# A change to a kernel

A Trainium2 kernel in raw Bass. Each change is traced through the code before it is run; then its result is given, and at the end why.

## The inputs

The reference program's inputs, by name, type and shape:

~~~text
x: float32 [8, 128, 128]
ctx_1024: float32 [8, 77, 128]
mask_Bx1xSxS2_bk1: bool [8, 1, 128, 77]
L0_xattn_Wq: float32 [128, 128]
L0_xattn_bq: float32 [128]
L0_xattn_Wk: float32 [128, 128]
L0_xattn_bk: float32 [128]
L0_xattn_Wv: float32 [128, 128]
L0_xattn_bv: float32 [128]
L0_xattn_Wo: float32 [128, 128]
L0_xattn_bo: float32 [128]
L0_ffn_Wg: float32 [8, 128]
L0_ffn_W1: float32 [8, 512, 128]
L0_ffn_b1: float32 [8, 512]
L0_ffn_Wo: float32 [128, 256]
L0_ffn_bo: float32 [128]
L1_xattn_ln_gamma: float32 [128]
L1_xattn_ln_beta: float32 [128]
L1_xattn_w_q: float32 [128, 1024]
L1_xattn_w_kv: float32 [128, 2048]
L1_xattn_w_out: float32 [1024, 128]
L1_xattn_b_out: float32 [128]
L1_xattn_gate: float32 [1]
L1_ffn_router_w: float32 [128, 16]
L1_ffn_gate_w: float32 [16, 128, 64]
L1_ffn_up_w: float32 [16, 128, 64]
L1_ffn_down_w: float32 [16, 64, 128]
L1_ffn_shared_gate_w: float32 [128, 128]
L1_ffn_shared_up_w: float32 [128, 128]
L1_ffn_shared_down_w: float32 [128, 128]
~~~

## The kernel

This version passes the check below. Parts that the changes do not touch are left out, as marked.

~~~python
from contextlib import ExitStack
import concourse.bass as bass
from concourse import mybir
B, S, D, K, H = 8, 128, 128, 77, 16
HK = H * K
KC = (HK + 127) // 128
KLAST = HK - 128 * (KC - 1)
HD = D // H
KEYS = 128 // H
OW = HD + 1
NK = B * K
NKH = NK // 2
E0, F0 = 8, 256
EP = 4
E1, F1, FS = 16, 64, 128
EI = E1 * F1
IC = (EI + FS) // 128
HEADS = [(0, 5), (5, 10), (10, 16)]
CHUNKS = [(0, 4), (4, 8), (8, 10)]
PT_BANKS_A, PT_BANKS = (3, 4, 3), (3, 4, 7)
START_A, START_B, START_C, START_D = 0, B + .5, 2 * B + 1, 3 * B + 2.5
ICHUNKS = [(0, 4), (4, 8), (8, 9)]
WIDE = 2 * EI + 2 * FS + E1
WPIECE = WIDE // B
EPS, EPS_TOP = 1e-5, 1e-9
MASKED = -1e15
BIG = 3.0e38
RC = (NK + 127) // 128
def context_rows(c):
    return min(128, NK - 128 * c)
def segments(c):
    out, row = [], 0
    while row < context_rows(c):
        tile, key = divmod(128 * c + row, K)
        n = min(K - key, context_rows(c) - row)
        out.append((tile, key, row, n))
        row += n
    return out
def rows_of(c):
    return 128 if c < KC - 1 else KLAST
class Tile:
    def __init__(self, n, odd):
        self.n, self.odd = n, odd
    def back(self, k):
        return Tile(self.n - k, (self.odd + k) % 2)
    def pairs(self, per):
        return (self.n - self.odd) * (per // 2)
    def live(self):
        return not isinstance(self.n, int) or 0 <= self.n < B
def steps(eng, lag, step):
    first = max(2, lag + lag % 2)
    for n in range(first):
        step(Tile(n, n % 2))
    with eng.Fori(0, (B - first) // 2) as i:
        for odd in range(2):
            step(Tile(i * 2 + (first + odd), odd))
    for n in range(B, B + lag):
        step(Tile(n, n % 2))
class Phase:
    def __init__(self, start, ahead, lag, step, before=None):
        self.start, self.ahead, self.lag, self.step, self.before = start, ahead, lag, step, before
        self.first = max(2, lag + lag % 2)
    def slot(self, n):
        return self.start + n - self.ahead
    def part(self, numbers):
        for n in numbers:
            for at in self.step(Tile(n, n % 2)):
                yield self.slot(n) + at
    def loop(self, eng):
        with eng.Fori(0, (B - self.first) // 2) as i:
            for odd in range(2):
                for _ in self.step(Tile(i * 2 + (self.first + odd), odd)):
                    pass
def beside(tail, head):
    a, b = next(tail, None), next(head, None)
    while a is not None or b is not None:
        if b is None or (a is not None and a <= b):
            a = next(tail, None)
        else:
            b = next(head, None)
def joined(eng, phases):
    tail, end = iter(()), 0
    for phase in phases:
        while phase.slot(phase.first) < end:
            phase.first += 2
        if phase.before:
            phase.before()
        beside(tail, phase.part(range(phase.first)))
        phase.loop(eng)
        tail, end = phase.part(range(B, B + phase.lag)), phase.slot(B + phase.lag)
    beside(tail, iter(()))
def wait(eng, sem, value):
    if not isinstance(value, int) or value > 0:
        eng.wait_ge(sem, value)
class Chain:
    def __init__(self, eng, sem, per):
        self.eng, self.sem, self.per = eng, sem, per
    def made(self, ins):
        ins.then_inc(self.sem, 1)
    def need(self, t, k):
        self.eng.wait_ge(self.sem, t.n * self.per + k)
def build(nc, x, ctx_t, mask, w0, bv, cols, rows, w1, b1, wg, wo0, wq, wk, wv, wout, gate, gu, rsh, down,
          ident, hmask, vmask, out):
    f32, f32r, bf16, u8 = mybir.dt.float32, mybir.dt.float32r, mybir.dt.bfloat16, mybir.dt.uint8
    ALU, ACT, AX = mybir.AluOpType, mybir.ActivationFunctionType, mybir.AxisListType
    vw_dram = nc.dram_tensor("vw_scratch", [B, HK, D], f32, kind="Internal").ap()
    v_dram = nc.dram_tensor("v_scratch", [B, K, D], f32, kind="Internal").ap()
    with ExitStack() as stack:
        def sb(name, shape, dt=f32, on=stack):
            return on.enter_context(nc.sbuf_tensor(name, shape, dt))
        def sem(name):
            return stack.enter_context(nc.semaphore(name))
        bank = [stack.enter_context(nc.psum_tensor(f"bank{i}", [128, 512], f32)) for i in range(8)]
        xr = sb("xr", [128, B, D])
        rows_s = sb("rows_s", [128, 3, D])
        w0_s = sb("w0_s", [128, 4, D])
        wo0_s = sb("wo0_s", [128, 2, D])
        id_s = sb("id_s", [128, 2, 128])
# ... lines 119 to 121 left out
        bv_s = sb("bv_s", [1, D])
# ... lines 123 to 152 left out
            cols_s = sb("cols_s", [128, 4], on=early)
# ... lines 154 to 196 left out
        def loaded(eng, *which):
            for n in which:
                eng.wait_ge(load[n], 16)
# ... lines 200 to 211 left out
        a_pt, a_pt_done = sem("a_pt"), sem("a_pt_done")
# ... lines 213 to 233 left out
        c_bias0 = sem("c_bias0")
        c_pt, c_pt_done = sem("c_pt"), sem("c_pt_done")
        c_y, c_y_done, c_xh, c_xt, c_xt_done = sem("c_y"), sem("c_y_done"), sem("c_xh"), sem("c_xt"), sem("c_xt_done")
        c_chain, c_chain_y = sem("c_chain"), sem("c_chain_y")
        d_prep_hi, d_prep = sem("d_prep_hi"), sem("d_prep")
        d_sh, d_gu, d_tanh, d_tanh_sh, d_z, d_sh_done, d_mul = (
            sem("d_sh"), sem("d_gu"), sem("d_tanh"), sem("d_tanh_sh"), sem("d_z"), sem("d_sh_done"), sem("d_mul"))
        d_neg, d_exp, d_comb = sem("d_neg"), sem("d_exp"), sem("d_comb")
        d_it5, d_it6, d_it5_done, d_it6_done = sem("d_it5"), sem("d_it6"), sem("d_it5_done"), sem("d_it6_done")
        scores_max, d_lg_done, d_z1 = sem("scores_max"), sem("d_lg_done"), sem("d_z1")
        d_y, d_y_done, d_out, d_chain = sem("d_y"), sem("d_y_done"), [sem("d_out0"), sem("d_out1")], sem("d_chain")
        G_K, G_V, G_WQ, G_A, G_M, G_XT, G_Q, G_WG, G_B = 0, 2, 4, 6, 10, 14, 16, 18, 19
        N_B = 2 * H
        G_VW = G_B + N_B
        N_FIRST = G_VW + 4 * RC
        def stored_by(c):
            return 16 * sum(len(segments(i)) for i in range(c % 2, c + 1, 2))
        def columns(tensor, t, width):
            return tensor[:, bass.ds(t.n * width, width)]
        def tile_of(tensor, t):
            if isinstance(t.n, int):
                return tensor[:, t.n, :]
            return tensor[:, bass.ds(t.n, 1), :].rearrange("p o d -> p (o d)")
        block = stack.enter_context(nc.Block())
        @block.sync
        def _(sp):
            srcs = {"ctx": (ctx_s[:, :], ctx_t), "w0": (w0_s[:, :, :], w0), "wq": (wq_s[:, :], wq),
                    "wk": (wk_s[:, :, :], wk),
                    "gate": (gate_s[:, :], gate.broadcast_to([128, 1])), "wout": (wout_s[:, :, :], wout),
                    "wv": (wv_s[:, :, :], wv),
                    "wg": (wg_s[:, :], wg), "w1": (w1_s[:, :, :], w1), "b1": (b1_s[:, :], b1)}
            for n, (dst, src) in srcs.items():
                sp.dma_start(dst, src).then_inc(load[n], 16)
            whole = RC - 1
            for i in range(2):
                sp.wait_ge(first_done[(G_V + i) % 8], (G_V + i) // 8 + 1)
            v_flat = v_dram.rearrange("b k d -> (b k) d")
            sp.dma_start(v_flat[0:128 * whole].rearrange("(c p) d -> p c d", p=128),
                         v_rows[:, 0:whole, :]).then_inc(v_stored, 16)
            sp.dma_start(v_flat[128 * whole:NK], v_rows[0:context_rows(whole), whole, :]).then_inc(v_stored, 16)
            for c in range(RC):
                sp.wait_ge(vw_act, 2 * c + 2)
                sp.wait_ge(vw_dve, 2 * c + 2)
                for tile, key, row, n in segments(c):
                    dst = vw_dram[tile].rearrange("(h k) d -> k h d", h=H)[key:key + n]
                    sp.dma_start(dst, vws[row:row + n, c % 2, :, :].rearrange("k a (h d) -> k (a h) d", h=4)
                                 ).then_inc(vw_stored[c % 2], 16)
            def fetch_values(t):
                wait(sp, a_masked, (t.n - 1) * len(CHUNKS))
                for k in range(KEYS):
                    n = len(range(k, K, KEYS))
                    src = v_dram[bass.ds(t.n, 1), k:k + (n - 1) * KEYS + 1:KEYS, :]
                    sp.dma_start(vw[k * H:(k + 1) * H, t.odd, 0:n, :],
                                 src.broadcast_to([H, n, D])).then_inc(a_values[t.odd], 16)
            sp.wait_ge(v_stored, 32)
            steps(sp, 0, fetch_values)
            for c in (RC - 2, RC - 1):
                sp.wait_ge(vw_stored[c % 2], stored_by(c))
            sp.dma_start(wide_s[:, 0:2 * EI], gu).then_inc(load["gu"], 16)
            sp.dma_start(wide_s[:, 2 * EI:], rsh).then_inc(load["rsh"], 16)
            sp.dma_start(down_s[:, :, :], down).then_inc(load["down"], 16)
            def fetch(t):
                if isinstance(t.n, int):
                    sp.wait_ge(a_masked, B * len(CHUNKS))
                wait(sp, c_y, t.n - 1)
                src = vw_dram[bass.ds(t.n, 1), :, :]
                sp.dma_start(vw[:, t.odd, 0:KC - 1, :],
                             src[:, 0:128 * (KC - 1), :].rearrange("o (c p) d -> p (o c) d", p=128)
                             ).then_inc(c_vw[t.odd], 16)
                sp.dma_start(vw[0:KLAST, t.odd, KC - 1, :],
                             src[:, 128 * (KC - 1):HK, :].rearrange("o p d -> p (o d)")
                             ).then_inc(c_vw[t.odd], 16)
            steps(sp, 0, fetch)
            def result(t):
                sp.wait_ge(d_y_done, t.n + 1)
                sp.dma_start(out[bass.ds(t.n, 1), :, :].rearrange("o s d -> s (o d)"),
                             yb[:, t.odd, :]).then_inc(d_out[t.odd], 16)
            steps(sp, 0, result)
            for s in d_out:
                sp.wait_ge(s, 16 * (B // 2))
        @block.gpsimd
        def _(pool):
            ps = nc.gpsimd
            own = [0]
            def link(ins):
                own[0] += 1
                ins.then_inc(pool_first, 1)
                pool.wait_ge(pool_first, own[0])
# ... lines 322 to 325 left out
            def inverse_root(t, var_sem, scale_sem):
                pool.wait_ge(var_sem, t.n + 1)
                u = slice(t.odd, t.odd + 1)
                ps.tensor_tensor(scale[:, u], var[:, u], root[:, 0:1], ALU.pow).then_inc(scale_sem, 1)
# ... lines 330 to 345 left out
            for u in range(2):
                ps.tensor_copy(vbd[:, u, :, :].rearrange("p c (h o) -> p c h o", o=OW)[:, :, :, HD],
                               vmask_s[:, :].rearrange("p (h o) -> p h o", o=HD)[:, :, 0].unsqueeze(1)
                               .broadcast_to([128, KC, H])).then_inc(ones_done, 1)
            def step_a(ahead):
                yield 0
                if ahead.live():
                    wait(pool, a_scores, (ahead.n - 1) * 3)
                    ps.tensor_copy(lhs[:, ahead.odd, :], columns(q_t, ahead, S))
                    ps.tensor_tensor(kbd[:, ahead.odd, :].rearrange("p (h k) -> p h k", h=H),
                                     columns(k_t, ahead, K).unsqueeze(1).broadcast_to([128, H, K]),
                                     hmask_s[:, :].unsqueeze(2).broadcast_to([128, H, K]),
                                     ALU.mult).then_inc(a_prep, 1)
                yield 0.85
                if ahead.back(3).live():
                    inverse_root(ahead.back(3), a_var, a_scale)
                yield .9
                if ahead.live():
                    wait(pool, w1t_ready, ahead.n)
                    rows4 = w1_s[:, bass.ds(ahead.n * 4, 4), :]
                    ps.tensor_tensor(w1f[:, :, 0:D - 1], rows4[:, :, 0:D - 1],
                                     rows4[:, :, D - 1:D].broadcast_to([128, 4, D - 1]), ALU.subtract)
                    ps.tensor_copy(w1f[:, :, D - 1], b1_s[:, bass.ds(ahead.n * 4, 4)]).then_inc(w1_done, 1)
# ... lines 369 to 384 left out
            def before_b():
                for c in (RC - 2, RC - 1):
                    pool.wait_ge(vw_stored[c % 2], stored_by(c))
                pool.wait_ge(tanh_done, 1)
                ps.tensor_scalar(rows_s[:, 2, :], rows_s[:, 2, :], tanh_g[:, 0:1], None, ALU.mult).then_inc(c_bias0, 1)
            def before_c():
                loaded(pool, "gu", "rsh")
            def step_c(ahead):
# ... lines 393 to 398 left out
                if ahead.back(2).live():
                    q = ahead.back(2)
                    pool.wait_ge(c_rs, q.n + 1)
                    pq = p[:, q.odd, :].rearrange("p (h k) -> p h k", h=H)
                    ps.tensor_tensor(pq, pq, rinv[:, q.odd, :].unsqueeze(2).broadcast_to([128, H, K]),
                                     ALU.mult).then_inc(c_norm, 1)
                yield 0.7
                if ahead.back(4).live():
                    inverse_root(ahead.back(4), c_var, c_scale)
                yield 0.8
                if ahead.live():
                    pool.wait_ge(wide_act, ahead.n + 1)
                    ps.tensor_tensor(columns(wide_lo, ahead, WPIECE), columns(wide_s, ahead, WPIECE),
                                     columns(wide_hi, ahead, WPIECE).bitcast(f32), ALU.subtract).then_inc(wide_done, 1)
            def weigh(t, half):
                pool.wait_ge(d_z, t.n * 2 + half + 1)
                pool.wait_ge(d_comb, t.n + 1)
                if half == 0:
                    wait(pool, d_it6, t.n - 1)
                    wait(pool, d_it5, (t.n - 1) * 2)
                ps.tensor_tensor(
                    inter[:, t.odd, half * 512:(half + 1) * 512].rearrange("p (e f) -> p e f", f=F1),
                    z2[:, half, :].rearrange("p (e f) -> p e f", f=F1),
                    comb[:, t.odd, half * 8:half * 8 + 8].unsqueeze(2).broadcast_to([128, 8, F1]),
                    ALU.mult).then_inc(d_mul, 1)
            def step_d(t):
                yield 0.3
                if t.back(1).live():
                    weigh(t.back(1), 1)
                yield 0.7
                if t.live():
                    weigh(t, 0)
            joined(pool, [Phase(START_A, 1, 3, step_a), Phase(START_B, 0, 3, step_b, before_b),
                          Phase(START_C, 1, 4, step_c, before_c), Phase(START_D, 0, 1, step_d)])
        @block.scalar
        def _(act):
            ac = nc.scalar
            srcs = {"cols": (cols_s[:, :], cols), "bv": (bv_s[:, :], bv), "ident": (id_s[:, :, :], ident), "x": (xr[:, :, :], x), "rows": (rows_s[:, :, :], rows.unsqueeze(0).broadcast_to([128, 3, D])),
                    "mask": (mask_s[:, :, :], mask), "hmask": (hmask_s[:, :], hmask),
                    "vmask": (vmask_s[:, :], vmask), "wo0": (wo0_s[:, :, :], wo0)}
            for n, (dst, src) in srcs.items():
                act.dma_start(dst, src).then_inc(load[n], 16)
            def group(g):
                act.wait_ge(first_ready[g % 8], g // 8 + 1)
                return bank[g % 8]
            loaded(act, "ctx")
            ac.activation(ctx_hi[:, :], ctx_s[:, :], ACT.Copy).then_inc(ctx_split, 1)
            loaded(act, "cols")
            for i in range(2):
                g = G_K + i
                ac.activation(k_t[:, i * NKH:(i + 1) * NKH], group(g)[:, 0:NKH], ACT.Identity,
                              bias=cols_s[:, 1:2]).then_inc(first_done[g % 8], 1)
            for i in range(2):
                g = G_V + i
                c0, c1, n = (0, RC - 1, 128) if i == 0 else (RC - 1, RC, context_rows(RC - 1))
                ac.activation(v_rows[0:n, c0:c1, :],
                              group(g)[0:n, 0:(c1 - c0) * D].rearrange("p (c d) -> p c d", d=D),
                              ACT.Copy).then_inc(first_done[g % 8], 1)
            loaded(act, "ident")
            ac.activation(idb[:, :], id_s[:, 0, :], ACT.Copy).then_inc(consts_done, 1)
            def wq_group(i):
                g = G_WQ + i
                src = group(g)[:, :].rearrange("p (c d) -> p c d", c=4)
                for h in range(2):
                    half = slice(64 * h, 64 * h + 64)
                    last = ac.activation(pair_q[half, 4 * i:4 * i + 4, h, :], src[half, :, :], ACT.Copy)
                last.then_inc(first_done[g % 8], 1)
# ... lines 466 to 476 left out
            def high(g0, hi, i):
                ac.activation(hi[:, i * 512:(i + 1) * 512], group(g0 + i)[:, :], ACT.Copy).then_inc(hi_done, 1)
# ... lines 479 to 485 left out
            for i in range(2):
                g = G_Q + i
                ac.activation(q_t[:, i * 512:(i + 1) * 512], group(g)[:, :], ACT.Identity,
                              bias=cols_s[:, 0:1]).then_inc(first_done[g % 8], 1)
            g = G_WG
            ac.activation(wgt[:, :], group(g)[:, 0:E0], ACT.Copy).then_inc(first_done[g % 8], 1)
# ... lines 492 to 496 left out
            def value_rows(c, i):
                g, n = G_VW + 4 * c + i, context_rows(c)
                if i < 2 and c >= 2:
                    act.wait_ge(vw_stored[c % 2], stored_by(c - 2))
                ac.activation(vws[0:n, c % 2, i, :], group(g)[0:n, :], ACT.Copy).then_inc(vw_act, 1)
            for c in range(RC):
                value_rows(c, 0)
                value_rows(c, 2)
            def copy_probs(q, c, src, used, ready, done):
                c0, c1 = CHUNKS[c]
                if c == 0:
                    wait(act, used, q.n - 1)
                act.wait_ge(ready, q.n * 3 + c + 1)
                src = src[:, 0:(c1 - c0) * 128].rearrange("p (c q) -> p c q", q=128)
                if c < 2:
                    ins = ac.activation(pt[:, q.odd, c0:c1, :], src, ACT.Copy)
                else:
                    ac.activation(pt[:, q.odd, c0:c0 + 1, :], src[:, 0:1, :], ACT.Copy)
                    ins = ac.activation(pt[0:KLAST, q.odd, c0 + 1, :], src[0:KLAST, 1, :], ACT.Copy)
                ins.then_inc(done, 1)
            def probs_a(q, c):
                copy_probs(q, c, bank[PT_BANKS_A[c]], a_ready[6], a_pt, a_pt_done)
            def exp_a(t, g):
                h0, h1 = HEADS[g]
                act.wait_ge(a_sub, t.n * 3 + g + 1)
                cut = p[:, t.odd, :].rearrange("p (k h) -> p k h", h=H)[:, :, h0:h1]
                ac.activation(cut, cut, ACT.Exp, scale=HD ** -0.5).then_inc(a_exp, 1)
            def step_a(t):
                q1, q2 = t.back(1), t.back(2)
                q3 = t.back(3)
                yield .1
                if q3.live():
                    act.wait_ge(a_ready[7], q3.n * 3 + 3)
                    ac.activation(columns(xn_t, q3, S), bank[7][:, 256:384], ACT.Copy).then_inc(a_done[7], 1)
                for c in range(2):
                    yield .15
                    if q1.live():
                        probs_a(q1, c)
                yield 0.2
                if q2.live():
                    act.wait_ge(a_ready[7], q2.n * 3 + 1)
                    ac.activation(ot[:, q2.odd, 0:128], bank[7][:, 0:128], ACT.Copy).then_inc(a_done[7], 1)
                yield .3
                if q1.live():
                    probs_a(q1, 2)
                yield 0.4
                if t.live():
                    exp_a(t, 0)
                yield .5
                if t.live():
                    act.wait_ge(w1t_ready, t.n + 1)
                    ac.activation(w1_hi[:, bass.ds(t.n, 1), :].rearrange("p o f -> p (o f)"), bank[5][:, :],
                                  ACT.Copy).then_inc(w1t_hi, 1)
                yield 0.6
                if t.live():
                    exp_a(t, 1)
                yield 0.7
                if t.live():
                    exp_a(t, 2)
            def router_exp(t, n, neg_sem, exp_sem):
                act.wait_ge(neg_sem, t.n + 1)
                ac.activation(ee[:, t.odd, 0:n], lg[:, 0:n], ACT.Exp, bias=neg[:, t.odd:t.odd + 1],
                              accum_out=ssum[:, t.odd:t.odd + 1]).then_inc(exp_sem, 1)
            def halves(t, there, n, used, m, hi_sem):
                act.wait_ge(there, n)
                wait(act, used, m)
                ac.activation(lhs_hi[:, t.odd, :], columns(xn_t, t, S), ACT.Copy).then_inc(hi_sem, 1)
            def tanh_b(t, e):
                act.wait_ge(b_h, t.n * E0 + e + 1)
                ac.activation(th[:, e % 4, :], bank[e % 4][:, F0:2 * F0], ACT.Tanh, scale=0.5).then_inc(b_tanh, 1)
            def step_b(ahead):
                t, q1, q2, q3 = ahead.back(1), ahead.back(2), ahead.back(3), ahead.back(4)
                yield 0
                if q1.live():
                    tanh_b(q1, 6)
                    tanh_b(q1, 7)
                yield .15
                if t.live():
                    tanh_b(t, 0)
                yield .25
                if t.live():
                    tanh_b(t, 1)
                if q2.live():
                    act.wait_ge(b_gt, q2.n + 1)
                    ac.activation(ot[:, q2.odd, :], bank[5][:, 0:256], ACT.Copy).then_inc(b_gt_done, 1)
                yield .35
                if t.live():
                    router_exp(t, E0, b_neg, b_exp)
                if ahead.live():
                    halves(ahead, a_done[7], ahead.n * 3 + 3, b_h, (ahead.n - 1) * E0, b_prep_hi)
                yield .45
                if t.live():
# ... lines 589 to 602 left out
            def before_b():
                for c in (RC - 2, RC - 1):
                    act.wait_ge(vw_stored[c % 2], stored_by(c))
                loaded(act, "gu", "rsh")
            def probs_c(q, c):
                copy_probs(q, c, bank[PT_BANKS[c]], c_y, c_pt, c_pt_done)
            def exp_c(t, g):
                h0, h1 = HEADS[g]
                act.wait_ge(c_sub, t.n * 3 + g + 1)
                cut = p[:, t.odd, h0 * K:h1 * K]
                ac.activation(cut, cut, ACT.Exp, scale=64 ** -0.5).then_inc(c_exp, 1)
# ... lines 614 to 633 left out
            def tanh_d(t, h):
                act.wait_ge(d_gu, t.n * 2 + h + 1)
                ac.activation(tg[:, h, :], bank[2 * h][:, :], ACT.Tanh, scale=0.5).then_inc(d_tanh, 1)
# ... lines 637 to 664 left out
        def _(dve):
            ve = nc.vector
            own = [0]
            def link(ins):
                own[0] += 1
                ins.then_inc(dve_first, 1)
                dve.wait_ge(dve_first, own[0])
            def group(g):
                dve.wait_ge(first_ready[g % 8], g // 8 + 1)
                return bank[g % 8]
            def row_stats(chain, t):
                chain.made(ve.bn_stats(out=st[:, t.odd, :], in_=tile_of(xr, t)))
            def row_mean(chain, t):
                chain.made(ve.bn_aggr(out=ag[:, t.odd, :], in_=st[:, t.odd, :]))
            def row_var(chain, t, var_sem, twice=False):
                u = t.odd
                chain.need(t, 2)
                ve.tensor_scalar(var[:, u:u + 1], ag[:, u, 1:2], 1.0 + EPS if twice else 1.0,
                                 EPS * EPS if twice else EPS, ALU.mult, ALU.add).then_inc(var_sem, 1)
            def normed(row, t, scale_sem, xh_sem, last=None):
                u = t.odd
                dve.wait_ge(scale_sem, t.n + 1)
                n = D if last is None else D - 1
                if last is not None:
                    ve.memset(xh[:, u, D - 1:D], last)
                ve.tensor_scalar(xh[:, u, 0:n], row[:, 0:n], ag[:, u, 0:1], scale[:, u:u + 1],
                                 ALU.subtract, ALU.mult).then_inc(xh_sem, 1)
            loaded(dve, "cols", "ident")
            link(ve.tensor_scalar(tt[:, :], id_s[:, 1, :], cols_s[:, 2:3], None, ALU.mult))
            ve.tensor_copy(tt[:, D - 1:D], cols_s[:, 3:4]).then_inc(tt_done, 1)
            dve.wait_ge(ctx_split, 1)
            loaded(dve, "ctx")
            ve.tensor_tensor(ctx_lo[:, :], ctx_s[:, :], ctx_hi[:, :].bitcast(f32), ALU.subtract).then_inc(ctx_split, 1)
            loaded(dve, "x")
            for b in range(B):
                link(ve.bn_stats(out=st[:, b % 2, :], in_=xr[:, b, :]))
                link(ve.bn_aggr(out=ag8[:, b, :], in_=st[:, b % 2, :]))
            ve.tensor_scalar(var8[:, :], ag8[:, :, 1], EPS, None, ALU.add).then_inc(var8_done, 1)
            dve.wait_ge(scale8_done, 1)
            for b in range(B):
                ve.tensor_scalar(xh0[:, b, :], xr[:, b, :], ag8[:, b, 0:1], scale8[:, b:b + 1],
                                 ALU.subtract, ALU.mult).then_inc(xh0_done, 1)
            loaded(dve, "mask")
            ve.tensor_scalar(maskneg[:, :, :], mask_s[:, :, :], MASKED, None, ALU.mult).then_inc(consts_done, 1)
            link(ve.memset(mark[:, :], BIG))
            link(ve.memset(lg[:, :], BIG))
# ... lines 711 to 730 left out
            def maximum(t, g, scores):
                h0, h1 = HEADS[g]
                dve.wait_ge(scores, t.n * 3 + g + 1)
                ve.tensor_reduce(mx[:, t.odd, h0:h1], bank[g][:, 0:(h1 - h0) * K].rearrange("p (h k) -> p h k", k=K),
                                 AX.X, ALU.max).then_inc(scores_max, 1)
            def minus_max(t, g, first, sub, heads):
                h0, h1 = HEADS[g]
                dve.wait_ge(scores_max, (first + t.n) * 3 + g + 1)
                ve.tensor_tensor(heads[:, h0:h1, :],
                                 bank[g][:, 0:(h1 - h0) * K].rearrange("p (h k) -> p h k", k=K),
                                 mx[:, t.odd, h0:h1].unsqueeze(2).broadcast_to([128, h1 - h0, K]),
                                 ALU.subtract).then_inc(sub, 1)
            chain_o, chain_ya = Chain(dve, a_chain, 1), Chain(dve, a_chain_y, 2)
            def by_key(t):
                return p[:, t.odd, :].rearrange("p (k h) -> p h k", h=H)
            def by_head(t):
                return p[:, t.odd, :].rearrange("p (h k) -> p h k", h=H)
            def mask_values(t, c):
                c0, c1 = CHUNKS[c]
                if c == 0:
                    wait(dve, a_ready[6], t.n - 1)
                    dve.wait_ge(a_values[t.odd], t.pairs(16 * KEYS) + 16 * KEYS)
                last = c == len(CHUNKS) - 1
                for j0, j1, n in ((c0, c1, 128),) if not last else ((c0, c1 - 1, 128), (c1 - 1, c1, KLAST)):
                    ins = ve.tensor_tensor(
                        vbd[0:n, t.odd, j0:j1, :].rearrange("p c (h o) -> p c h o", o=OW)[:, :, :, 0:HD],
                        vw[0:n, t.odd, j0:j1, :].rearrange("p c (h o) -> p c h o", o=HD),
                        vmask_s[0:n, :].rearrange("p (h o) -> p h o", o=HD).unsqueeze(1)
                        .broadcast_to([n, j1 - j0, H, HD]), ALU.mult)
                ins.then_inc(a_masked, 1)
            def step_a(t):
# ... lines 762 to 772 left out
                if q.live():
                    chain_o.need(q, 1)
                    ve.tensor_tensor(o_n[:, q.odd, :, :], heads[:, :, 0:HD],
                                     rinv[:, q.odd, :].unsqueeze(2).broadcast_to([128, H, HD]),
                                     ALU.mult).then_inc(a_done[6], 1)
                yield .12
                if last.live():
                    normed(tile_of(xr, last), last, a_scale, a_xh, 1.0)
                yield 0.15
                if t.live():
# ... lines 783 to 786 left out
                if t.live():
                    maximum(t, 1, a_scores)
                    wait(dve, a_pt, (t.n - 1) * 3)
                    minus_max(t, 0, 0, a_sub, by_key(t))
                yield .3
                if q1.live():
                    mask_values(q1, 2)
                if t.live():
                    maximum(t, 2, a_scores)
                yield 0.45
                if q.live():
                    row = tile_of(xr, q)
                    dve.wait_ge(a_ready[7], q.n * 3 + 2)
                    ve.tensor_tensor(row, bank[7][:, 128:256], row, ALU.add).then_inc(a_done[7], 1)
                if q.live():
                    dve.wait_ge(a_done[7], q.n * 3 + 2)
                yield .5
                if t.live():
                    minus_max(t, 1, 0, a_sub, by_key(t))
                if q.live():
                    row_stats(chain_ya, q)
                yield 0.65
                if q.live():
                    chain_ya.need(q, 1)
                if t.live():
                    minus_max(t, 2, 0, a_sub, by_key(t))
# ... lines 813 to 824 left out
            def before_b():
                for c in (RC - 2, RC - 1):
                    dve.wait_ge(vw_stored[c % 2], stored_by(c))
            def largest(chain, t, n):
                chain.made(ve.max(out=top[:, :], in_=lg[:, 0:n]))
            def mark_top(chain, t, neg_sem):
                chain.need(t, 2)
                ve.tensor_scalar(neg[:, t.odd:t.odd + 1], top[:, 0:1], -1.0, None, ALU.mult).then_inc(neg_sem, 1)
                chain.made(ve.tensor_copy(mark[:, 0:2], top[:, 0:2]))
            def without_top(chain, t, n):
                chain.made(ve.match_replace(out=lr[:, 0:n + 6], in_to_replace=mark[:, :],
                                            in_values=lg[:, 0:n + 6], imm_value=-BIG))
            def select(t, n, logits_done):
                ve.tensor_tensor(sel[:, 0:n], lr[:, 0:n], lg[:, 0:n], ALU.is_lt).then_inc(logits_done, 1)
            def selected(chain, t, n, logits_done, exp_sem):
                dve.wait_ge(logits_done, t.n + 1)
                dve.wait_ge(exp_sem, t.n + 1)
                chain.made(ve.tensor_tensor(es[:, 0:n], ee[:, t.odd, 0:n], sel[:, 0:n], ALU.mult))
            chain_rb, chain_yb = Chain(dve, b_chain, 10), Chain(dve, b_chain_y, 2)
            def low_half(t, hi_sem, done_sem):
                dve.wait_ge(hi_sem, t.n + 1)
                ve.tensor_tensor(lhs_lo[:, t.odd, :], columns(xn_t, t, S), lhs_hi[:, t.odd, :].bitcast(f32),
                                 ALU.subtract).then_inc(done_sem, 1)
            def gated(t, e):
                dve.wait_ge(b_tanh, t.n * E0 + e + 1)
                if e < EP:
                    wait(dve, b_part, (t.n - 1) * 2 + 1)
                else:
                    wait(dve, b_sum, (t.n - 1) * (E0 - EP) + e - EP + 1)
                ve.scalar_tensor_tensor(out=ub[:, e, :], in0=th[:, e % 4, :], scalar=1.0,
                                        in1=bank[e % 4][:, 0:F0], op0=ALU.add, op1=ALU.mult).then_inc(b_u, 1)
            def add_expert(q, k):
                if k == 0:
                    dve.wait_ge(b_acc, q.n + 1)
                    dve.wait_ge(b_u, q.n * E0 + E0)
                wait(dve, b_sum, q.n * (E0 - EP) + k)
                ve.scalar_tensor_tensor(out=gb[:, q.odd, :], in0=ub[:, EP + k, :],
                                        scalar=comb[:, q.odd, EP + k:EP + k + 1], in1=gb[:, q.odd, :],
                                        op0=ALU.mult, op1=ALU.add).then_inc(b_sum, 1)
# ... lines 864 to 948 left out
            def row_sum(t, g):
                h0, h1 = HEADS[g]
                dve.wait_ge(c_exp, t.n * 3 + g + 1)
                ins = ve.tensor_reduce(rs[:, t.odd, h0:h1],
                                       p[:, t.odd, h0 * K:h1 * K].rearrange("p (h k) -> p h k", k=K),
                                       AX.X, ALU.add)
                if g == len(HEADS) - 1:
                    ins.then_inc(c_chain, 1)
            def step_c(t):
# ... lines 958 to 988 left out
                if t.live():
                    wait(dve, c_pt, (t.n - 1) * 3)
                    minus_max(t, 0, B, c_sub, by_head(t))
                if q.live():
# ... lines 993 to 1005 left out
            def before_d():
                link(ve.memset(lg[:, E1:24], BIG))
            def gate(t, h):
                dve.wait_ge(d_tanh, t.n * 2 + h + 1)
                ve.scalar_tensor_tensor(out=z1[:, h, :], in0=tg[:, h, :], scalar=1.0, in1=bank[2 * h][:, :],
                                        op0=ALU.add, op1=ALU.mult).then_inc(d_z1, 1)
            def gate_times_up(t, h):
                dve.wait_ge(d_z1, t.n * 2 + h + 1)
                wait(dve, d_mul, (t.n - 1) * 2 + h + 1)
                ve.tensor_tensor(z2[:, h, :], z1[:, h, :], bank[2 * h + 1][:, :], ALU.mult).then_inc(d_z, 1)
            def step_d(ahead):
# ... lines 1017 to 1025 left out
                if q2.live():
                    wait(dve, d_out[q2.odd], q2.pairs(16))
                    dve.wait_ge(d_y, q2.n + 1)
                    ve.tensor_tensor(yb[:, q2.odd, :], bank[7][:, 0:D], tile_of(xr, q2), ALU.add).then_inc(d_y_done, 1)
                yield 0.25
                if t.live():
# ... lines 1032 to 1066 left out
        def _(pe):
            te = nc.tensor
            def mm3(dst, a_hi_, a_lo_, b_hi_, b_lo_):
                te.matmul(dst, a_hi_, b_hi_, start=True, stop=False)
                te.matmul(dst, a_hi_, b_lo_, start=False, stop=False)
                return te.matmul(dst, a_lo_, b_hi_, start=False, stop=True)
            taken_by = {}
            def group(g):
                if g - 8 in taken_by:
                    pe.wait_ge(*taken_by[g - 8])
                elif g >= 8:
                    pe.wait_ge(first_done[g % 8], g // 8)
                return bank[g % 8]
            def ready(ins, g):
                ins.then_inc(first_ready[g % 8], 1)
            loaded(pe, "ctx", "w0")
# ... lines 1083 to 1142 left out
            for i in range(4):
                pe.wait_ge(first_done[(G_M + i) % 8], (G_M + i) // 8 + 1)
            for c in range(RC):
                n = context_rows(c)
                lines = slice(128 * c, 128 * c + n)
                for i in range(4):
                    g, cut = G_VW + 4 * c + i, slice(i * 512, (i + 1) * 512)
                    dst = group(g)[0:n, :]
                    if i % 2:
                        taken_by[g] = vw_dve, 2 * c + i // 2 + 1
                    else:
                        taken_by[g] = vw_act, 2 * c + i // 2 + 1
                    ready(mm3(dst, ctx_hi[:, lines], ctx_lo[:, lines], m_hi[:, cut], m_lo[:, cut]), g)
            pe.wait_ge(consts_done, 2)
            pe.wait_ge(ones_done, 2)
            def empty(t, i):
                taken(t, *taken_by[max(g for g in taken_by if g % 8 == i)])
            def taken(t, sem, value):
                if isinstance(t.n, int) and t.n == 0:
                    pe.wait_ge(sem, value)
            def scores_a(t, g):
                h0, h1 = HEADS[g]
                dst = bank[g][:, 0:(h1 - h0) * K]
                wait(pe, a_sub, (t.n - 1) * 3 + g + 1)
                empty(t, g)
                te.matmul(dst, lhs[:, t.odd, :], kbd[:, t.odd, h0 * K:h1 * K], start=True, stop=False)
                te.matmul(dst.rearrange("p (h k) -> p h k", k=K), idb[:, :],
                          maskneg[:, bass.ds(t.n, 1), :].broadcast_to([128, h1 - h0, K]),
                          start=False, stop=True).then_inc(a_scores, 1)
            def probs(q, c, banks, ready, done):
                c0, c1 = CHUNKS[c]
                before = c - 1 - banks[:c][::-1].index(banks[c]) if banks[c] in banks[:c] else None
                if before is not None:
                    pe.wait_ge(done, q.n * 3 + before + 1)
                else:
                    wait(pe, done, (q.n - 1) * 3 + 3 - banks[::-1].index(banks[c]))
                dst = bank[banks[c]]
                for j in range(c0, c1):
                    m = rows_of(j)
                    last = te.transpose(dst[0:m, (j - c0) * 128:(j - c0 + 1) * 128],
                                        p[:, q.odd, j * 128:j * 128 + m], id_s[:, 0, :])
                last.then_inc(ready, 1)
            def step_a(t):
                q1, q2, q3 = t.back(1), t.back(2), t.back(3)
                def probs_a(c):
                    if q1.live():
                        if c == 0:
                            pe.wait_ge(a_exp, q1.n * 3 + 3)
                        empty(q1, PT_BANKS_A[c])
                        probs(q1, c, PT_BANKS_A, a_pt, a_pt_done)
                yield 0
                if t.live():
                    pe.wait_ge(a_prep, t.n + 1)
                    scores_a(t, 0)
                yield .05
                probs_a(0)
                yield .08
                if t.live():
                    scores_a(t, 1)
                yield .1
                if q3.live():
                    pe.wait_ge(a_xh, q3.n + 1)
                    te.transpose(bank[7][:, 256:384], xh[:, q3.odd, :], id_s[:, 0, :]).then_inc(a_ready[7], 1)
                yield .12
                probs_a(1)
                yield .15
                if q2.live():
                    pe.wait_ge(a_done[6], q2.n + 1)
                    wait(pe, a_done[7], q2.n * 3)
                    empty(q2, 7)
                    te.transpose(bank[7][:, 0:128], o_n[:, q2.odd, :, :].rearrange("p h o -> p (h o)"),
                                 id_s[:, 0, :]).then_inc(a_ready[7], 1)
                yield .25
                if t.live():
                    scores_a(t, 2)
                yield .27
                probs_a(2)
                yield .3
                if t.live():
                    pe.wait_ge(w1_done, t.n + 1)
                    wait(pe, w1t_done, t.n)
                    empty(t, 5)
                    for j in range(4):
                        last = te.transpose(bank[5][:, j * 128:(j + 1) * 128], w1f[:, j, :], id_s[:, 0, :])
                    last.then_inc(w1t_ready, 1)
                yield .32
                if q2.live():
                    pe.wait_ge(a_done[7], q2.n * 3 + 1)
                    te.matmul(bank[7][:, 128:256], ot[:, q2.odd, 0:128], w0_s[:, 3, :],
                              start=True, stop=True).then_inc(a_ready[7], 1)
                for c in range(len(CHUNKS)):
                    yield .55 + .1 * c
                    if q1.live():
                        if c == 0:
                            pe.wait_ge(a_masked, (q1.n + 1) * len(CHUNKS))
                            wait(pe, a_done[6], q1.n)
                        pe.wait_ge(a_pt_done, q1.n * 3 + c + 1)
                        for j in range(*CHUNKS[c]):
                            m = rows_of(j)
# ... lines 1242 to 1245 left out
            def before_b():
                pe.wait_ge(first_done[G_WG % 8], G_WG // 8 + 1)
                pe.wait_ge(w1t_done, B)
                loaded(pe, "wo0")
            def experts(t, e0, e1):
                for e in range(e0, e1):
                    if e < 3:
                        taken(t, a_sub, (B - 1) * 3 + e + 1)
                    elif e == 3:
                        taken(t, a_pt_done, B * 3)
                    wait(pe, b_u, t.n * E0 + e - 3)
                    mm3(bank[e % 4][:, :], lhs_hi[:, t.odd, :], lhs_lo[:, t.odd, :], w1_hi[:, e, :],
                        w1_lo[:, e, :]).then_inc(b_h, 1)
            def step_b(t):
                q2, q3 = t.back(2), t.back(3)
                yield .05
                if t.live():
                    pe.wait_ge(b_prep, t.n + 1)
                    taken(t, a_pt_done, (B - 1) * 3 + 2)
                    wait(pe, b_lg_done, t.n)
                    te.matmul(bank[4][:, 0:E0], lhs_hi[:, t.odd, :].bitcast(f32), wgt[:, :], start=True, stop=False)
# ... lines 1267 to 1272 left out
                if q2.live():
                    pe.wait_ge(b_sum, (q2.n + 1) * (E0 - EP))
                    wait(pe, b_gt_done, q2.n)
                    for c in range(2):
                        last = te.transpose(bank[5][:, c * 128:(c + 1) * 128],
                                            gb[:, q2.odd, c * 128:(c + 1) * 128], id_s[:, 0, :])
                    last.then_inc(b_gt, 1)
                yield .35
                if t.live():
                    experts(t, 2, 3)
                yield .5
                if t.live():
                    experts(t, 3, 4)
                if q2.live():
                    pe.wait_ge(b_gt_done, q2.n + 1)
                    wait(pe, b_y_done, q2.n)
                    taken(q2, a_done[6], B)
                    te.matmul(bank[6][:, 0:D], ot[:, q2.odd, 0:128], wo0_s[:, 0, :], start=True, stop=False)
                    te.matmul(bank[6][:, 0:D], ot[:, q2.odd, 128:256], wo0_s[:, 1, :], start=False,
                              stop=True).then_inc(b_y, 1)
                yield .6
                if t.live():
                    experts(t, 4, 5)
# ... lines 1296 to 1298 left out
                if q3.live():
                    pe.wait_ge(b_xh, q3.n + 1)
                    wait(pe, b_xt_done, q3.n)
                    taken(q3, a_done[7], B * 3)
                    te.transpose(bank[7][:, 0:128], xh[:, q3.odd, :], id_s[:, 0, :]).then_inc(b_xt, 1)
                yield .8
                if t.live():
# ... lines 1306 to 1309 left out
            def step_c(t):
# ... lines 1311 to 1321 left out
                for c in range(len(CHUNKS)):
                    yield .3 + .08 * c
                    if q2.live():
                        if c == 0:
                            pe.wait_ge(c_norm, q2.n + 1)
                            taken(q2, b_u, B * E0)
                            taken(q2, b_lg_done, B)
                        if c == 2:
                            taken(q2, b_xt_done, B)
                        probs(q2, c, PT_BANKS, c_pt, c_pt_done)
                for c in range(len(CHUNKS)):
                    yield .6 + .1 * c
                    if q2.live():
                        if c == 0:
                            pe.wait_ge(c_vw[q2.odd], q2.pairs(32) + 32)
                            wait(pe, c_y_done, q2.n)
                            taken(q2, b_gt_done, B)
                            taken(q2, c_bias0, 1)
                            te.matmul(bank[5][:, 0:D], one[0:1, :], rows_s[0:1, 2, :], start=True, stop=False)
                        pe.wait_ge(c_pt_done, q2.n * 3 + c + 1)
                        for j in range(*CHUNKS[c]):
                            m = rows_of(j)
# ... lines 1344 to 1348 left out
                if q3.live():
                    pe.wait_ge(c_xh, q3.n + 1)
                    wait(pe, c_xt_done, q3.n)
                    taken(q3, b_y_done, B)
                    te.transpose(bank[6][:, 0:128], xh[:, q3.odd, :], id_s[:, 0, :]).then_inc(c_xt, 1)
            def before_d():
                pe.wait_ge(wide_done, B)
                loaded(pe, "down")
            def wide(t, dst, at, n):
                return mm3(dst, lhs_hi[:, t.odd, :], lhs_lo[:, t.odd, :], wide_hi[:, at:at + n], wide_lo[:, at:at + n])
            def step_d(t):
                q = t.back(1)
                def inner(c, b, ready, done, n):
                    c0, c1 = ICHUNKS[c]
                    wait(pe, done, n)
                    for j in range(c0, c1):
                        last = te.transpose(bank[b][:, (j - c0) * 128:(j - c0 + 1) * 128],
                                            inter[:, q.odd, j * 128:(j + 1) * 128], id_s[:, 0, :])
                    last.then_inc(ready, 1)
                def gate_up(h, up):
                    if not up:
                        wait(pe, d_z, (t.n - 1) * 2 + h + 1)
                    last = wide(t, bank[2 * h + up][:, :], up * EI + h * 512, 512)
                    if up:
                        last.then_inc(d_gu, 1)
# ... lines 1374 to 1415 left out
def kernel(x, ctx_1024, mask_Bx1xSxS2_bk1, L0_xattn_Wq, L0_xattn_bq, L0_xattn_Wk, L0_xattn_bk, L0_xattn_Wv,
# ... lines 1417 to 1456 left out
    for name, a in arrays.items():
        a = np.ascontiguousarray(a)
        feeds[name + "_in"] = a
        args[name] = nc.dram_tensor(name + "_in", a.shape, mybir.dt.from_np(a.dtype), kind="ExternalInput").ap()
    args["out"] = nc.dram_tensor("out_0", (B, S, D), mybir.dt.float32, kind="ExternalOutput").ap()
# ... lines 1462 to 1464 left out
~~~

## The check

Each version is built for the chip and then run in the instruction-level simulator with its race detector on. The run must end, and the outputs must be finite and agree with the reference within bounds. A version can fail by a data race, a semaphore race, a deadlock, NaN or inf, wrong values, a read of memory that it has not written, or a refusal by the build. The simulator fills memory that was never written with NaN and refuses most reads of bytes that still belong to an earlier tile. The race detector takes semaphore waits and drains, with what follows from them, as order. Queue order serves between TensorE's matmuls and transposes, except in the row-tile case below; on another engine it does not order a compute instruction's write after an earlier compute instruction's read, whatever the distance. It also counts as data races, when nothing orders them, two engines on one PSUM bank and 32-partition quadrant, reads included; two matmuls from different row tiles of one tiling mode into one bank and quadrant; and two Pool instructions in which different Q7 cores both read or both write the same 16 partitions, the cores being counted from each operand's start partition. A wait on an engine's compute instruction covers its earlier compute instructions. Most reads of SBUF or PSUM bytes last written under another tensor's name are refused, padding included.

## Change 1, to the kernel above

~~~diff
--- before.py
+++ after.py
@@ -18,7 +18,7 @@
 HEADS = [(0, 5), (5, 10), (10, 16)]
 CHUNKS = [(0, 4), (4, 8), (8, 10)]
 PT_BANKS_A, PT_BANKS = (3, 4, 3), (3, 4, 7)
-START_A, START_B, START_C, START_D = 0, B + .5, 2 * B + 1, 3 * B + 2.5
+START_A, START_B, START_C, START_D = 0, B, 2 * B + .5, 3 * B + 2
 ICHUNKS = [(0, 4), (4, 8), (8, 9)]
 WIDE = 2 * EI + 2 * FS + E1
 WPIECE = WIDE // B
@@ -524,7 +524,8 @@
             def step_a(t):
                 q1, q2 = t.back(1), t.back(2)
                 q3 = t.back(3)
-                yield .1
+                late = 0 if t.live() else .4
+                yield .1 + late
                 if q3.live():
                     act.wait_ge(a_ready[7], q3.n * 3 + 3)
                     ac.activation(columns(xn_t, q3, S), bank[7][:, 256:384], ACT.Copy).then_inc(a_done[7], 1)
@@ -532,7 +533,7 @@
                     yield .15
                     if q1.live():
                         probs_a(q1, c)
-                yield 0.2
+                yield 0.2 + late
                 if q2.live():
                     act.wait_ge(a_ready[7], q2.n * 3 + 1)
                     ac.activation(ot[:, q2.odd, 0:128], bank[7][:, 0:128], ACT.Copy).then_inc(a_done[7], 1)
@@ -793,14 +794,15 @@
                     mask_values(q1, 2)
                 if t.live():
                     maximum(t, 2, a_scores)
-                yield 0.45
+                late = 0 if t.live() else .1
+                yield 0.45 + late
                 if q.live():
                     row = tile_of(xr, q)
                     dve.wait_ge(a_ready[7], q.n * 3 + 2)
                     ve.tensor_tensor(row, bank[7][:, 128:256], row, ALU.add).then_inc(a_done[7], 1)
                 if q.live():
                     dve.wait_ge(a_done[7], q.n * 3 + 2)
-                yield .5
+                yield .5 + late
                 if t.live():
                     minus_max(t, 1, 0, a_sub, by_key(t))
                 if q.live():
@@ -1199,13 +1201,14 @@
                 yield .08
                 if t.live():
                     scores_a(t, 1)
-                yield .1
+                late = 0 if t.live() else .4
+                yield .1 + late
                 if q3.live():
                     pe.wait_ge(a_xh, q3.n + 1)
                     te.transpose(bank[7][:, 256:384], xh[:, q3.odd, :], id_s[:, 0, :]).then_inc(a_ready[7], 1)
                 yield .12
                 probs_a(1)
-                yield .15
+                yield .15 + late
                 if q2.live():
                     pe.wait_ge(a_done[6], q2.n + 1)
                     wait(pe, a_done[7], q2.n * 3)
@@ -1225,7 +1228,7 @@
                     for j in range(4):
                         last = te.transpose(bank[5][:, j * 128:(j + 1) * 128], w1f[:, j, :], id_s[:, 0, :])
                     last.then_inc(w1t_ready, 1)
-                yield .32
+                yield .32 + late
                 if q2.live():
                     pe.wait_ge(a_done[7], q2.n * 3 + 1)
                     te.matmul(bank[7][:, 128:256], ot[:, q2.odd, 0:128], w0_s[:, 3, :],
~~~

### Trace

1. The hunks, in order.
- Constants: `START_B` 8.5 to 8, `START_C` 17 to 16.5, `START_D` 26.5 to 26. This moves phase B's head against A's tail in `beside`.
- ScalarE `step_a`: tail keys of the q3 copy (bank 7, `xn_t`) and the q2 copy (bank 7, `ot`) gain .4; semaphores `a_ready[7]`, `a_done[7]`.
- VectorE `step_a`: tail keys .45 and .5 gain .1 (bank 7 add into `xr`, `row_stats`).
- TensorE `step_a`: tail keys of both bank 7 transposes and the bank 7 matmul gain .4.

2. Mechanics. The code after a yield is emitted when that key is consumed, and `beside` takes the tail when `a <= b`. Order within one generator is unchanged, so a late key holds back everything behind it in its step. No wait, count or operand changes; only the merge of tail and head moves. B and C both move by .5, so B/C stays as it was, and so does C/D. Only the A/B joint changes. The `Phase` lists of ScalarE, VectorE and TensorE are left out. Visible code gives TensorE A lag 3 (q3) and ScalarE B working one tile ahead.

3. Loop starts. For TensorE A, `end = slot(11) = 11`. TensorE B has lag 3, so `first = 4`, and `slot(4) = 12` is not below 11. Pool A has ahead 1, lag 3, so `end = 10` against `slot(4) = 12`. ScalarE B with ahead 1 and lag 4 has `slot(4)` = 11 against `end` = 11, and `<` is strict. No `first` moves, so every tail key (below 11) still precedes the B loop.

4. TensorE merged order. Tail steps n = 8, 9, 10, with B tile n at 8 + n.
- 8.05: `probs_a(0)` for tile 7 (tail wins the tie), then B tile 0's logits: `pe.wait_ge(b_prep, 1)` and `taken(t, a_pt_done, (B - 1) * 3 + 2)`, that is 23.
- Tail next yields 8.08, then 8.1 + .4 = 8.5, the q3 transpose.
- `probs_a(1)` for tile 7 stands after that transpose in the generator, so it is emitted only once 8.5 is consumed.

5. Was 23 reachable in the passing version? There B tile 0's key was 8.55, and `probs_a(1)` had key 8.12 and `probs_a(2)` 8.27. All tile 7 `probs_a` transposes preceded the wait. Now the head key is 8.05, under the assumption of ahead 0 for TensorE B; the list is left out, but `step_b(t)` uses t directly and waits on `b_prep`, made from ScalarE's `halves(ahead, ...)` one step earlier.

6. Count `a_pt_done`. `copy_probs` increments `done` once per chunk, three per tile. Tiles 0 to 6 give 21; chunk 0 of tile 7 gives 22; chunk 1 of tile 7 gives 23. That copy waits `act.wait_ge(ready, q.n * 3 + c + 1)` = `a_pt >= 23`. `a_pt` is raised by `last.then_inc(ready, 1)` in TensorE's `probs`, value 23 by `probs_a(1)` of tile 7. The wait is meant for bank 4, `PT_BANKS_A[1]`, which the logits matmul overwrites.

7. Does TensorE issue `probs_a(1)` for tile 7 before the wait for 23? Run `beside`: a = 8.0, b = 8.05. Tail advances (t not live), a = 8.05; tie, tail emits `probs_a(0)`, a = 8.08. Now a > b, so the head advances and emits the waits on `b_prep` and `a_pt_done >= 23` and the bank 4 matmul. `probs_a(1)` follows later in the same stream, after key 8.5. Even without `late` its key 8.12 would lie behind 8.05. `taken` emits the wait because `t.n` is the integer 0 in the head part. TensorE therefore stops at a wait for 23 while `a_pt_done` can reach only 22: ScalarE waits on `a_pt >= 23`, whose producer sits behind the blocked wait. That is a cycle of two engines.

8. Does the conclusion depend on the unseen ahead value? With ahead a, B tile 0's key is 8.05 − a. The passing version had 8.55 − a and needed it above 8.12, which allows a = 0 or a fraction up to .43, or a negative value. Any a of 0 or more keeps the key below 8.5, so the cycle holds. A negative a of −1 would put the key at 9.05 and remove it. Test against the printed timing: Pool's B phase has ahead 0 and lag 3 like TensorE's q3. ScalarE names `ahead.back(1)` as t, with `tanh_b(t, 0)` at .15 and `router_exp(t, ...)` at .35, matching TensorE's t at .05 onwards in the same slot when ScalarE has ahead 1 and TensorE 0. The value 0 fits every printed line.

9. Is the A tail placed at 8? Pool's list has `Phase(START_A, 1, 3, step_a)`, with Pool preparing one tile ahead and `inverse_root(ahead.back(3))` at .85 feeding VectorE's `normed` and TensorE's q3 transpose in the next slot. For Pool step n, slot n − 1, tile n − 3; TensorE handles that tile as q3 at step n, slot n with ahead 0. This agrees, so the tail begins at slot 8.

10. Anything met before the hang? Up to key 8 the streams equal the passing ones on TensorE. On ScalarE and VectorE, B's step 0 with ahead 1 was emitted in `beside` after A's loop in both versions; in the changed version its keys 7.x precede all tail keys. `halves` for tile 0 waits `a_done[7] >= 3`, long met. ScalarE's B step 1 (slot 8) now puts `tanh_b(t, 0)` at 8.15 ahead of the delayed tail at 8.5; it waits `b_h >= 1`, produced by TensorE after the blocked wait, and stands ahead of ScalarE's `probs_a(q1, 0)` and `(q1, 1)`. So ScalarE blocks as well, and `a_pt_done` stays at 21. No access runs past these two blocked waits.

11. Build. No new instruction, operand or allocation; semaphore values are unchanged, so nothing is offered for refusal. The VectorE shifts only move bank 7 reads that keep their `a_ready[7]` waits, and they are never reached in the tail.

12. Weighing. The cycle of step 7 is fixed by emission order and holds on every schedule; ScalarE's early `tanh_b` closes a second one. A race from `ot`, `xh` or bank reuse between A's tail and B's head would come only after these waits pass. The remaining doubt is the unprinted phase lists. The forecast is a deadlock at the start of phase B.

Verdict before the run: it deadlocks (chance of passing: 6 in 100).

### Result

The version deadlocked.

~~~text
DeadlockException: Deadlock detected!
simulate(): machine quiescent with 48 timeline(s) still parked — deadlock:
  core 0 I-1016: parked on SemWait { wait: SyncWait { sync_type: semaphore, id: 181, ant_name: Some("b_h"), wait_mode: sem_ge_imm, wait_value: Some(1), wait_reg: None }, receive_overhead_ns: 8 }
  core 0 I-2015: parked on SemWait { wait: SyncWait { sync_type: semaphore, id: 179, ant_name: Some("b_lg"), wait_mode: sem_ge_imm, wait_value: Some(1), wait_reg: None }, receive_overhead_ns: 7 }
  core 0 I-212: parked on SemWait { wait: SyncWait { sync_type: semaphore, id: 166, ant_name: Some("a_masked"), wait_mode: sem_ge_imm, wait_value: Some(24), wait_reg: None }, receive_overhead_ns: 0 }
  core 0 I-3891: parked on SemWait { wait: SyncWait { sync_type: semaphore, id: 164, ant_name: Some("a_pt_done"), wait_mode: sem_ge_imm, wait_value: Some(23), wait_reg: None }, receive_overhead_ns: 29 }
[cut]
~~~

## Trying a fix

Steps 7 and 10 found it: `a_pt_done` 23 parks TensorE, `b_h` 1 ScalarE; `b_lg` 1 and `a_masked` 24 follow. `probs_a` must precede B's head on both engines, so `late` shrinks to .1 and B starts .25 early, instead of dropping either.

~~~diff
--- before.py
+++ after.py
@@ -19,5 +19,5 @@
 CHUNKS = [(0, 4), (4, 8), (8, 10)]
 PT_BANKS_A, PT_BANKS = (3, 4, 3), (3, 4, 7)
-START_A, START_B, START_C, START_D = 0, B, 2 * B + .5, 3 * B + 2
+START_A, START_B, START_C, START_D = 0, B + .25, 2 * B + .75, 3 * B + 2.25
 ICHUNKS = [(0, 4), (4, 8), (8, 9)]
 WIDE = 2 * EI + 2 * FS + E1
@@ -525,5 +525,5 @@
                 q1, q2 = t.back(1), t.back(2)
                 q3 = t.back(3)
-                late = 0 if t.live() else .4
+                late = 0 if t.live() else .1
                 yield .1 + late
                 if q3.live():
@@ -1202,5 +1202,5 @@
                 if t.live():
                     scores_a(t, 1)
-                late = 0 if t.live() else .4
+                late = 0 if t.live() else .1
                 yield .1 + late
                 if q3.live():
~~~

TensorE now issues `probs_a(1)` at 8.2 and `probs_a(2)` at 8.27, ahead of the logits at 8.3. ScalarE copies chunks 0 and 1 at 8.2 and chunk 2 at 8.3, ahead of `tanh_b` at 8.4, so 23 and 24 arrive. VectorE's add at 8.55 follows TensorE's 8.42. B/C and C/D spacing stays. The risk is a left-out head key or a shared buffer at the A/B joint; passing is likelier. Chance of passing: 77 in 100.

The patched version passed the check.

The pass shows both waits now clear; the patched version was not run on a chip. The patch cures the order and adds no wait, but gives up half of the earlier start and .3 of `late` on two engines. No run tested a hunk alone. "`probs_a` must precede B's head" is too wide: ScalarE's B step 0 has 7.x keys. The head keys, and `b_lg` and `a_masked` as followers, rest partly on left-out lines.

## Why change 1 failed

The rule comes from the code: `beside` merges phase A's tail with phase B's head by key, and an engine cannot pass an unmet wait. Before the change the same waits stood in the code. The start of 8.5 protected them: TensorE's head key was 8.55 and `tanh_b(t, 0)` had 8.65, both after the tile 7 `probs_a` work they depend on.

A chip would hang too (not run); the Trainium skill's "Debugging Trainium Hangs" names unsatisfiable semaphore waits as a cause.

The trace in hindsight. Steps 6 and 7 decided it with TensorE's order; step 10 found the ScalarE wait that closes the cycle met in the run.

Step 7 is false in "`a_pt_done` can reach only 22: ScalarE waits on `a_pt >= 23`". ScalarE parks earlier, in `tanh_b`, and the count stays at 21, as step 10 corrected. Step 12 calls that cycle "a second one", but it is the one in the message. Step 7's cycle lies behind it; the patched version has neither.

Steps 3, 5, 8, 9 and 10 inferred ahead values from left-out `Phase` lists; the parked waits agree with TensorE 0 and ScalarE 1. Step 11's "never reached in the tail" rested on left-out VectorE lines. Its "only move bank 7 reads" is false: the add also writes `xr`, and `row_stats`, moved too, reads `xr` and writes `st`.

To carry over. When a change moves a phase start or a tail key in a merge like `beside`, rerun the merge by hand for each engine. Check that every head wait on the old phase's counts, and every head wait on another engine's new-phase output, is emitted after the tail work on the same engine that its producer depends on.
